# A change to a kernel

A Trainium2 kernel in raw Bass. Each change is traced through the code before it is run; then its result is given, and at the end why.

## The kernel

This version passes the check below. Parts that the changes do not touch are left out, as marked.

~~~python
from contextlib import ExitStack
import numpy as np
import concourse.bass as bass
from concourse import mybir
F32 = mybir.dt.float32
I32 = mybir.dt.int32
U32 = mybir.dt.uint32
ALU = mybir.AluOpType
ACT = mybir.ActivationFunctionType
AX = mybir.AxisListType
P = 128
STOP = 99
class Signal:
    def __init__(self, sem, unit, credit):
        self.sem, self.unit, self.credit = sem, unit, credit
    def at(self, count):
        return count * self.unit + self.credit * self.unit
    def again(self, total):
        return Signal(self.sem, self.unit, self.credit + total)
def build(nc, L0_attn_x, L0_attn_W_pe, L0_attn_b_pe, L0_attn_stt_energy, L0_attn_W_fc, L0_attn_gamma,
# ... lines 21 to 24 left out
    NB, L, D = L0_attn_x.shape
    T = NB * L
    NT = T // P
    TPB = L // P
    K = L0_attn_stt_energy.shape[-1]
    H = L0_attn_stt_energy.shape[1]
    HD = D // H
    HG = 4
    KP = 32
    GP = HG * KP
    NG = H // HG
    PAD = K - 1
    LN_EPS, GN_EPS = 1e-5, 1e-6
    with ExitStack() as ctx:
        def sb(name, *shape, dt=F32):
            return ctx.enter_context(nc.sbuf_tensor(name, list(shape), dt))
        def signal(name, unit=1, credit=0):
# ... lines 42 to 46 left out
        banks = ctx.enter_context(nc.psum_tensor("banks", [P, 8, 512], F32))
        bank = [banks[:, i, :] for i in range(8)]
        X = sb("X", P, NT, D)
        XN = sb("XN", P, NT, D)
        ident = sb("ident", P, P)
        ones = sb("ones", P, P)
# ... lines 53 to 66 left out
        ve = sb("ve", P, NT)
        std = sb("std", P, NT)
# ... lines 69 to 72 left out
        rstd = sb("rstd", P, NT)
        shift = sb("shift", P, NT)
        arena = sb("arena", P, 30000)
        def view(at, *shape, dt=None):
            n = int(np.prod(shape))
            v = arena[:, at:at + n]
            if dt is not None:
                v = v.bitcast(dt)
            if len(shape) == 1:
                return v
            names = "abcdef"[:len(shape)]
            return v.rearrange(f"p ({' '.join(names)}) -> p {' '.join(names)}",
                               **{n: s for n, s in zip(names[1:], shape[1:])})
# ... lines 86 to 92 left out
        wfcT_mm = signal("wfcT_mm")
# ... lines 94 to 148 left out
        rows_in = signal("rows_in")
        shifted_in = [signal(f"shifted_in{s}", 16) for s in range(2)]
        pad_zero = signal("pad_zero")
        gates = signal("gates")
# ... lines 153 to 168 left out
        conv_out = signal("conv_out")
        cvT_mm = signal("cvT_mm")
        cvT_ready = signal("cvT_ready")
        fc = signal("fc")
        res_ready = signal("res_ready")
# ... lines 174 to 183 left out
        logits_shifted = signal("logits_shifted")
        shift_ready = signal("shift_ready")
# ... lines 186 to 221 left out
        silu_ready = signal("silu_ready")
# ... lines 223 to 228 left out
        hqT_mm = signal("hqT_mm", credit=5)
        hqT_ready = signal("hqT_ready", credit=2)
        down_tile = signal("down_tile", credit=2)
        x2_ready = signal("x2_ready", credit=2)
        HID = L1_attn_ttt_gate.shape[1]
# ... lines 234 to 242 stand in the diff
        o5 += 4 * L + NT * NH2
        kTs = view(o5, 2, L)
        qTs = view(o5 + 2 * L, 2, L)
# ... lines 246 to 252 left out
        wide_made = wq_ready.again(1)
        affine_mm = wqT_mm.again(1)
        affine_ready = wqT_ready.again(3)
# ... lines 256 to 263 stand in the diff
        qT_dram = nc.dram_tensor("qT_scratch", (NB, D, L), F32, kind="Internal").ap()
        xT5_mm = xqT_mm.again(NB)
        xT5_ready = xqT_ready.again(NB)
        qkv_mm = gu_mm.again(NT)
        qk_biased = signal("qk_biased")
        v_biased = h_ready.again(NT)
# ... lines 270 to 274 left out
        unit_ready = signal("unit_ready")
# ... lines 276 to 289 left out
        GRAD_SCALE = 2.0 / (T * D)
        NORM_EPS = 1e-7 / GRAD_SCALE
        Wg_ = sb("ttt_gate_w", P, HID)
# ... lines 293 to 309 stand in the diff
        junk = view(o7 + 8 * HID, HID)
        o7 += 9 * HID
        nsA, nsM, nsB, nsC, nsT = (view(o7 + i * 3 * P, 3, P) for i in range(5))
# ... lines 313 to 316 left out
        tt = {k: signal(f"ttt_{k}", credit=5) for k in
              ("a", "sig", "s", "b", "h", "hT_mm", "hT", "pred", "dp", "dpT_mm", "dpT", "dh", "u", "w", "m", "da", "db", "gP", "gG", "gV")}
        k_load = [signal(f"k_load{s}", 16) for s in range(2)]
        ns = {k: signal(f"ns_{k}") for k in
              ("grad", "sq", "ssum", "root", "small", "inv", "gT_mm", "gT", "gram_mm", "A", "A2", "T", "B", "C_mm", "M_mm",
# ... lines 322 to 330 stand in the diff
        f_h = view(5 * L, 2, HC, L)
        pw_mm = signal("pw_mm")
        pw_ready = signal("pw_ready")
# ... lines 334 to 336 left out
        f_hr = signal("f_h", credit=2)
# ... lines 338 to 344 stand in the diff
        FCH = FF // P
        CT = -(-CAP // P)
# ... lines 347 to 351 left out
        w_rt = sb("w_rt", P, NE)
        b_rt = sb("b_rt", P, NE)
        code = sb("code", P, NE)
        NEK = TOPK * NE
# ... lines 356 to 358 left out
        before = sb("before", P, P)
        REGION = NE * CAP
        ROWS = TOPK * REGION
        RW = D + 3
        FR, ZR = 19, 15
        fill = view(25500, FR, RW)
# ... lines 365 to 373 stand in the diff
        OHK = view(o9, NT, NEK)
        o9 += NT * NEK
        gs = view(o9, 13, TPB)
        ge = view(o9 + 13 * TPB, 3, TPB, NE)
# ... lines 378 to 391 left out
        powers = sb("powers", P, 3, 2 * TPB)
# ... lines 393 to 400 stand in the diff
              "xn": ln["out"].again(3 * NT), "put": q_scaled, "counted": q_ready}
# ... lines 402 to 405 left out
        scattered = signal("scattered", 16)
# ... lines 407 to 418 left out
        bT = view(o10, CT * P)
# ... lines 420 to 425 left out
        b1_n = sb("b1_n", NE * FCH, P)
        b1_T = sb("b1_T", P, NE * FCH)
# ... lines 428 to 434 stand in the diff
        bn_load = [qT_saved[s].again(NB // 2) for s in range(2)]
        yo_put = [signal(f"yo_put{s}", 16) for s in range(2)]
        at_ready = qk_biased.again(NT)
        at_summed = sum_sq_ready.again(NB)
        merged = k_ready
        YO_FIRST = 1
# ... lines 441 to 458 left out
        GN_FIRST, LN_FIRST, GN_LAST, LN_LAST, LN3_FIRST, LN3_LAST = range(6)
# ... lines 460 to 478 left out
            v.tensor_scalar(v_e, t1, eps, None, ALU.add).then_inc(ln["ve"].sem, ln["ve"].unit)
# ... lines 480 to 483 left out
            dve.wait_ge(ln["std"].sem, ln["std"].at(CHAIN_OF[r]))
# ... lines 485 to 512 left out
            v.tensor_scalar(v_e, t0, eps, None, ALU.add).then_inc(ln["ve"].sem, ln["ve"].unit)
        def lot_root(act, lot):
            n0, n1 = LOTS[lot]
            act.wait_ge(ln["ve"].sem, ln["ve"].at(3 + lot))
            nc.scalar.activation(std[:, n0:n1], ve[:, n0:n1], ACT.Sqrt).then_inc(ln["std"].sem, ln["std"].unit)
# ... lines 518 to 523 left out
            dve.wait_ge(ln["std"].sem, ln["std"].at(3 + lot))
# ... lines 525 to 550 left out
            act.wait_ge(ln["ve"].sem, ln["ve"].at(CHAIN_OF[r]))
            nc.scalar.activation(std[:, n0:n1], ve[:, n0:n1], ACT.Sqrt).then_inc(ln["std"].sem, ln["std"].unit)
        WQ = w_tmp[:, 0, :].rearrange("p (a b) -> p a b", b=P)
        def weight_levels(dve, part):
# ... lines 555 to 557 left out
            xn, ex, mg, bg = (w_tmp[:, i, :] for i in range(4))
# ... lines 559 to 668 left out
        XB = X[:].rearrange("p (b c) d -> p b (c d)", b=NB)
        XNB = XN[:].rearrange("p (b c) d -> p b (c d)", b=NB)
        @block.sync
        def _(sp):
# ... lines 673 to 675 left out
            def const(dst, src):
                n_consts[0] += 1
                sp.dma_start(dst, src).then_inc(consts_in.sem, consts_in.unit)
            sp.wait_ge(zeroed.sem, zeroed.at(3))
            for half, b in enumerate((b_dyn, b_gate)):
                for j in range(HG):
                    sp.dma_start(b[j * KP:j * KP + K, :], L0_attn_b_pe[half * K:(half + 1) * K].unsqueeze(1)).then_inc(first_in.sem, first_in.unit)
# ... lines 683 to 685 left out
            sp.dma_start(w_fc[:], L0_attn_W_fc).then_inc(first_in.sem, first_in.unit)
# ... lines 687 to 694 stand in the diff
                const(Wv_[:], L1_attn_ttt_val)
                const(Wp_[:], L1_attn_ttt_proj.rearrange("(c p) d -> p c d", p=P))
                const(w_rt[:], L1_ffn_Wg)
# ... lines 698 to 779 left out
                sp.wait_ge(ex["tr"].sem, ex["tr"].at((e - 1) * 3))
# ... lines 781 to 810 left out
        def _(pool):
# ... lines 812 to 861 left out
            pool.iota(slot_at[:], [[P, CT]], base=0, channel_multiplier=1, allow_small_or_imprecise_dtypes=True).then_inc(rt_made.sem, rt_made.unit)
# ... lines 863 to 869 stand in the diff
            def x_beta(b):
# ... lines 871 to 873 left out
                pool.tensor_tensor(out=X[:, b * TPB:(b + 1) * TPB, :], in0=X[:, b * TPB:(b + 1) * TPB, :],
                                   in1=beta[:].unsqueeze(1).to_broadcast([P, TPB, D]), op=ALU.add).then_inc(xbeta_ready.sem, xbeta_ready.unit)
# ... lines 876 to 934 left out
            pool.wait_ge(ln["ve"].sem, ln["ve"].at(3 + LN_LAST))
            pool.tensor_tensor(out=std[:, n0:n1], in0=ve[:, n0:n1], in1=minus_half[:, 0:1].to_broadcast([P, n1 - n0]), op=ALU.pow).then_inc(ln["std"].sem, ln["std"].unit)
# ... lines 937 to 956 left out
            pool.wait_ge(yo_put[1].sem, yo_put[1].at(YO_FIRST))
            with pool.Fori(0, NB) as g:
                pool.tensor_tensor(out=X[:, bass.ds(g * TPB, TPB), :], in0=X[:, bass.ds(g * TPB, TPB), :],
                                               in1=b_proj[:].unsqueeze(1).to_broadcast([P, TPB, D]), op=ALU.add).then_inc(xb_ready.sem, xb_ready.unit)
            pool.memset(fill[:, :, 0:D], 0.0).then_inc(fill_made.sem, fill_made.unit)
            pool.memset(fill[:, :, D + 1:], 0.0)
# ... lines 963 to 968 stand in the diff
            def scatter(a):
                pool.indirect_dma_start(
                    out=buf_dram, out_offset=bass.IndirectOffsetOnAxis(ap=put_at[:, a:a + 1], axis=0),
                    in_=XR[:, a // TOPK, :], in_offset=None, bounds_check=ROWS - 1, oob_is_err=False).then_inc(scattered.sem, scattered.unit)
            pool.wait_ge(filled.sem, filled.at(N_FILLED))
            GA, LATE = TPB * TOPK, 2
            for g in range(1, NB + 2):
                lo, hi = (0 if g <= NB else TPB), (2 * TPB if g >= 2 else TPB)
                if g <= NB:
                    pool.wait_ge(rt["ve"].sem, rt["ve"].at(g))
                if g >= 2:
                    pool.wait_ge(rt["apart"].sem, rt["apart"].at(g - 1))
# ... lines 981 to 983 left out
                if g >= 3:
                    for a in range((g - 2) * GA - LATE, (g - 2) * GA):
                        scatter(a)
                if g >= 2:
                    pool.wait_ge(rt["gated"].sem, rt["gated"].at(3 * (g - 1)))
                    pool.wait_ge(rt["put"].sem, rt["put"].at(g - 1))
                    for a in range((g - 2) * GA, (g - 1) * GA - LATE):
                        scatter(a)
# ... lines 992 to 1011 left out
        def _(act):
# ... lines 1013 to 1207 left out
            for r in range(STEPS):
# ... lines 1209 to 1217 left out
                    nc.scalar.activation(hT[:, q, :], bank[2][:], ACT.Copy).then_inc(tt["hT"].sem, tt["hT"].unit)
# ... lines 1219 to 1225 left out
                for m in range(3):
                    act.wait_ge(ns["grad"].sem, ns["grad"].at(3 * r + m + 1))
                    if 3 * r + m:
                        act.wait_ge(ns["sq"].sem, ns["sq"].at(3 * r + m))
# ... lines 1230 to 1235 stand in the diff
                            act.wait_ge(ns["C_mm"].sem, ns["C_mm"].at(3 * ((NS_ITERS - 1) * r + it) + m + 1))
                            nc.scalar.activation(nsC[:, m, :], bank[4 + m][:, P:2 * P], ACT.Copy).then_inc(ns["C"].sem, ns["C"].unit)
# ... lines 1238 to 1243 left out
                        nc.scalar.activation(nsM[:, m, :], first_power, ACT.Copy).then_inc(ns["M"].sem, ns["M"].unit)
# ... lines 1245 to 1264 stand in the diff
                        z = g * HC + c
                        if c == 2 and g:
                            scaled_tokens(g - 1)
# ... lines 1268 to 1279 stand in the diff
                for j in range(4 * q, min(4 * q + 4, CT)):
                    r = P if j < CT - 1 else CL
                    ins = nc.scalar.activation(yo[0:r, b, j % 4, :], yo[0:r, b, j % 4, :], ACT.Copy, scale=y_gate[0:r, s, j:j + 1])
                ins.then_inc(y_scaled.sem, y_scaled.unit)
            act.wait_ge(ex["b1"].sem, ex["b1"].at(1))
# ... lines 1285 to 1287 left out
                act.wait_ge(ex["b1s"].sem, ex["b1s"].at(e + 1))
# ... lines 1289 to 1299 left out
            act.wait_ge(ex["b1s"].sem, ex["b1s"].at(NE))
# ... lines 1301 to 1310 left out
        def _(pe):
# ... lines 1312 to 1459 left out
            pe.wait_ge(level_step.sem, level_step.at(3 * 2 * NB))
# ... lines 1461 to 1466 stand in the diff
            m.then_inc(affine_mm.sem, affine_mm.unit)
            down(NB - 1, (NB - 1) % 2)
# ... lines 1469 to 1474 stand in the diff
                    pe.wait_ge(xT5_ready.sem, xT5_ready.at(g))
                for j in range(TPB):
                    m = nc.tensor.transpose(bank[0][:, j * P:(j + 1) * P], xs5[:, g % 2, j * P:(j + 1) * P], ident[:])
                m.then_inc(xT5_mm.sem, xT5_mm.unit)
# ... lines 1479 to 1494 left out
            for i in range(NB + 4):
                if i < NB:
                    pe.wait_ge(xT5_ready.sem, xT5_ready.at(i + 1))
                    for j in range(TPB):
                        if j == TPB - 1 and i + 1 < NB:
# ... lines 1500 to 1506 stand in the diff
                    turn_k_back(i - 4)
            pe.wait_ge(v_biased.sem, v_biased.at(NT))
            pe.wait_ge(kB_ready.sem, kB_ready.at(NB))
            pe.wait_ge(qT_ready.sem, qT_ready.at(NB))
            def mm(out_, lhsT, rhs, start=True, stop=True):
                return nc.tensor.matmul(out_, lhsT, rhs, start=start, stop=stop)
            for r in range(STEPS):
# ... lines 1514 to 1536 left out
                    pe.wait_ge(tt["hT"].sem, tt["hT"].at(N))
# ... lines 1538 to 1547 left out
                    pe.wait_ge(tt["hT"].sem, tt["hT"].at(N + 1))
                    pe.wait_ge(tt["dp"].sem, tt["dp"].at(N))
# ... lines 1550 to 1556 left out
                    pe.wait_ge(tt["dp"].sem, tt["dp"].at(N + 1))
# ... lines 1558 to 1597 left out
                mm(bank[0][:, 0:3], ones[:], gsm[:, 0, 0:3]).then_inc(ns["ssum"].sem, ns["ssum"].unit)
                for m in range(3):
                    pe.wait_ge(ns["gT"].sem, ns["gT"].at(3 * r + m + 1))
                    pe.wait_ge(ns["grad"].sem, ns["grad"].at(3 * r + 3))
# ... lines 1602 to 1607 stand in the diff
                        pe.wait_ge(ns["A"].sem, ns["A"].at(z + m + 1))
                        mm(bank[4 + m][:, 0:P], nsA[:, m, :], nsA[:, m, :]).then_inc(ns["A2"].sem, ns["A2"].unit)
                    for m in range(3):
                        pe.wait_ge(ns["B"].sem, ns["B"].at(z + m + 1))
                        if it < NS_ITERS - 1:
                            mm(bank[4 + m][:, P:2 * P], nsA[:, m, :], nsB[:, m, :]).then_inc(ns["C_mm"].sem, ns["C_mm"].unit)
                        if it:
                            mm(bank[m][:, 0:P], nsB[:, m, :], nsM[:, m, :]).then_inc(ns["M_mm"].sem, ns["M_mm"].unit)
                    if it < NS_ITERS - 1:
                        for m in range(3):
                            pe.wait_ge(ns["C"].sem, ns["C"].at(3 * ((NS_ITERS - 1) * r + it) + m + 1))
                            pe.wait_ge(ns["M"].sem, ns["M"].at(z + m + 1))
                            mm(bank[4 + m][:, 3 * P:4 * P], nsB[:, m, :], nsC[:, m, :]).then_inc(ns["A_mm"].sem, ns["A_mm"].unit)
                pe.wait_ge(ns["M"].sem, ns["M"].at(3 * NS_ITERS * (r + 1)))
# ... lines 1622 to 1674 stand in the diff
                    pe.wait_ge(q_load[s].sem, q_load[s].at(g // 2 + 1))
                    for c in range(HC):
                        z = g * HC + c
# ... lines 1678 to 1696 stand in the diff
                pe.wait_ge(merged.sem, merged.at(e + 1))
                for q in range(3):
                    z = 3 * e + q
                    pe.wait_ge(ex["bT"].sem, ex["bT"].at(z + 1 - 2))
# ... lines 1701 to 1703 left out
                    t.then_inc(ex["tr"].sem, ex["tr"].unit)
# ... lines 1705 to 1718 left out
                            pe.wait_ge(ex["bT"].sem, ex["bT"].at(3 * e + q + 1))
# ... lines 1720 to 1731 left out
                        pe.wait_ge(ex["bT"].sem, ex["bT"].at(3 * e + q + 1))
# ... lines 1733 to 1743 left out
                    pe.wait_ge(ex["bT"].sem, ex["bT"].at(1))
# ... lines 1745 to 1747 left out
                t.then_inc(ex["tr"].sem, ex["tr"].unit)
# ... lines 1749 to 1753 left out
            pe.wait_ge(ex["bT"].sem, ex["bT"].at(3 * NE))
        @block.vector
        def _(dve):
# ... lines 1757 to 1929 left out
# ... lines 1930 to 1935 stand in the diff
            lot_rstd(dve, LN3_LAST)
            def bias_qkv(g):
                for j in range(TPB):
# ... lines 1939 to 1945 stand in the diff
# ... lines 1946 to 1950 left out
                nc.vector.tensor_tensor(off, heads, squared, ALU.subtract).then_inc(nrm_step.sem, nrm_step.unit)
# ... lines 1952 to 1958 left out
# ... lines 1959 to 1964 stand in the diff
# ... lines 1965 to 1969 left out
            for r in range(STEPS):
# ... lines 1971 to 1980 left out
                def tile_(n, c):
# ... lines 1982 to 1994 left out
                    TT(t_w[:, q, :], t_sig[:, q, :], t_u[:, q, :], ALU.subtract).then_inc(tt["w"].sem, tt["w"].unit)
# ... lines 1996 to 2002 stand in the diff
# ... lines 2003 to 2030 left out
                        dve.wait_ge(ns["ident"].sem, ns["ident"].at(1))
# ... lines 2032 to 2035 left out
                        nc.vector.scalar_tensor_tensor(out=nsT[:, m, :], in0=nsA[:, m, :], scalar=NS_B, in1=aI[:], op0=ALU.mult, op1=ALU.add).then_inc(ns["T"].sem, ns["T"].unit)
                    for m in range(3):
                        dve.wait_ge(ns["A2"].sem, ns["A2"].at(z + m + 1))
                        dve.wait_ge(ns["T"].sem, ns["T"].at(z + m + 1))
# ... lines 2040 to 2049 left out
            rs = rt["step"]
# ... lines 2051 to 2057 stand in the diff
                ins.then_inc(rs.sem, rs.unit)
# ... lines 2059 to 2068 left out
                TT(powers[:, 0, 0:TPB], gs[:, 5, :], gs[:, 6, :], ALU.add).then_inc(rt["ve"].sem, rt["ve"].unit)
            def normalise_tokens(g):
# ... lines 2071 to 2079 left out
                    dve.wait_ge(rt["xn"].sem, rt["xn"].at(g))
                TT(gs[:, 7, :], gs[:, 5, :], powers[:, 2, 0:TPB], ALU.mult).then_inc(rs.sem, rs.unit)
                dve.wait_ge(rs.sem, rs.at(base + 7))
                v.scalar_tensor_tensor(gs[:, 12, :], gs[:, 8, :], -1.0, gs[:, 7, :], ALU.mult, ALU.mult).then_inc(rt["scale"].sem, rt["scale"].unit)
            def wide(x, n):
                return x.unsqueeze(2).to_broadcast([P, n, NE])
            def choices(g):
# ... lines 2087 to 2119 stand in the diff
                ratio, first, apart = powers[:, 2, TPB:], XR[:, tiles, D + 1], XR[:, tiles, D + 2]
# ... lines 2121 to 2125 left out
                v.scalar_tensor_tensor(apart, ratio, -1.0, first, ALU.add, ALU.mult).then_inc(gt.sem, gt.unit)
            def places(g):
                tiles, ps, base = slice(g * TPB, (g + 1) * TPB), rt["place"], PS * g
# ... lines 2129 to 2136 stand in the diff
                TT(gk[:, 2], gk[:, 1], place_base[:].unsqueeze(1).to_broadcast([P, TPB, NEK]), ALU.add)
                TT(run[:], run[:], gr, ALU.add).then_inc(ps.sem, ps.unit)
                dve.wait_ge(ps.sem, ps.at(base + 2))
                TT(gk[:, 1], gk[:, 0], gk[:, 2], ALU.add).then_inc(ps.sem, ps.unit)
                dve.wait_ge(ps.sem, ps.at(base + 3))
                TT(gk[:, 3], gk[:, 1], oh, ALU.mult).then_inc(ps.sem, ps.unit)
                dve.wait_ge(ps.sem, ps.at(base + 4))
                v.tensor_reduce(gp.rearrange("p c k -> p (c k)"), gk[:, 3].rearrange("p c (k e) -> p (c k) e", e=NE), AX.X, ALU.add).then_inc(ps.sem, ps.unit)
                dve.wait_ge(ps.sem, ps.at(base + 5))
                v.tensor_copy(put_at[:, g * TPB * TOPK:(g + 1) * TPB * TOPK], gp.rearrange("p c k -> p (c k)")).then_inc(rt["put"].sem, rt["put"].unit)
                dve.wait_ge(rt["put"].sem, rt["put"].at(g + 1))
            dve.wait_ge(rt_made.sem, rt_made.at(10))
            for g in range(NB + 2):
                if 1 <= g <= NB:
                    moments(g - 1)
                if g < NB:
                    s = g % 2
                    for c in range(HC):
# ... lines 2155 to 2157 left out
                        if c == 2 and g >= 2:
                            gates_of(g - 2)
                            places(g - 2)
                        dve.wait_ge(f_sr.sem, f_sr.at(z + 1))
                        if c == 0:
# ... lines 2163 to 2171 stand in the diff
                if 1 <= g <= NB:
# ... lines 2173 to 2189 left out
                    dve.wait_ge(ex["tr"].sem, ex["tr"].at(z + 1))
                    dve.wait_ge(ex["h_mm"].sem, ex["h_mm"].at(e * FCH * 3))
                    w = min(4, CT - 4 * q) * P if q < 2 else P + CL
                    v.tensor_copy(bT[:, q * 512:q * 512 + w], bank[(q + s) % 2][:, 0:w]).then_inc(ex["bT"].sem, ex["bT"].unit)
                v.tensor_copy(b1_s[:, s, :], b1_T[:, bass.ds(e * FCH, FCH)]).then_inc(ex["b1s"].sem, ex["b1s"].unit)
# ... lines 2195 to 2219 left out
            dve.wait_ge(ex["b1"].sem, ex["b1"].at(1))
# ... lines 2221 to 2230 left out
                dve.wait_ge(ex["tr"].sem, ex["tr"].at(q + 1))
                v.tensor_copy(bT[:, q * 512:q * 512 + w], bank[q % 2][:, 0:w]).then_inc(ex["bT"].sem, ex["bT"].unit)
            merge_piece(0)
            merge_piece(1)
            v.tensor_copy(b1_s[:, 0, :], b1_T[:, 0:FCH]).then_inc(ex["b1s"].sem, ex["b1s"].unit)
# ... lines 2236 to 2264 left out
    for i, (shape, dtype) in enumerate(_OUTS):
# ... lines 2266 to 2271 left out
~~~

## The check

Each version is built for the chip and then run in the instruction-level simulator with its race detector on. The run must end, and the outputs must be finite and agree with the reference within bounds. A version can fail by a data race, a semaphore race, a deadlock, NaN or inf, wrong values, a read of memory that it has not written, or a refusal by the build. The simulator fills memory that was never written with NaN and refuses most reads of bytes that still belong to an earlier tile.

## Change 1, to the kernel above

~~~diff
--- before.py
+++ after.py
@@ -234,9 +234,11 @@
         HC = HID // P
         NH2 = 2 * H
         QK = view(0, NT, 2 * D)
-        VN = view(2 * T // P * D, NT, D)
-        SQ = view(3 * T // P * D, NT, 2 * D)
-        o5 = 5 * T // P * D
+        NE = L1_ffn_W1.shape[0]
+        VN = view(2 * T // P * D, NT, D + NE)
+        VN_END = 2 * T // P * D + NT * (D + NE)
+        SQ = view(VN_END, NT, 2 * D)
+        o5 = VN_END + 2 * T // P * D
         xs5 = view(o5, 2, L)
         xT5 = view(o5 + 2 * L, 2, L)
         sum_sq = view(o5 + 4 * L, NT * NH2)
@@ -256,8 +258,15 @@
         kB_mm = turned.again(NB)
         kB_ready = cvT_ready.again(NB)
         assert o5 <= 30000, o5
-        w_qkv = sb("w_qkv", P, 3 * D)
-        b_qkv = sb("b_qkv", P, 3 * D)
+        w_qkv = sb("w_qkv", P, 3 * D + NE)
+        b_qkv = sb("b_qkv", P, 3 * D + NE)
+        w_router = w_qkv[:, 3 * D:]
+        router_sums = cvT_mm.again(NB)
+        router_made = conv_out.again(NB)
+        fold_mm = gates.again(NB * NG)
+        folded = rows_in.again(NB)
+        router_x = sb("router_x", P, NT, NE)
+        router_b = sb("router_b", P, NE)
         q_scale, q_bias, k_scale, k_bias = (sb(n, P, HD) for n in ("q_scale", "q_bias", "k_scale", "k_bias"))
         k_dram = nc.dram_tensor("k_scratch", (NB, P, L), F32, kind="Internal").ap()
         kT_dram = nc.dram_tensor("kT_scratch", (NB, D, L), F32, kind="Internal").ap()
@@ -293,17 +302,17 @@
         Wv_ = sb("ttt_val_w", P, HID)
         Wp_ = sb("ttt_proj_w", P, HC, D)
         WpT = sb("ttt_proj_wT", P, HID)
-        o6 = 3 * T // P * D
+        o6 = VN_END
         kT_l = view(0, 2, L)
         k_l = view(2 * L, 2, TPB, P)
         t_sig, t_s, t_u, t_w = (view(4 * L + i * 2 * HID, 2, HID) for i in range(4))
-        hT = view(3 * T // P * D, 2, HID)
-        t_da = view(3 * T // P * D + 2 * HID, 2, HID)
-        t_db = view(3 * T // P * D + 4 * HID, 2, HID)
-        t_h = view(3 * T // P * D + 6 * HID, 2, HID)
-        t_dp = view(3 * T // P * D + 8 * HID, 2, D)
-        t_dpT = view(3 * T // P * D + 8 * HID + 2 * D, 2, D)
-        o7 = 3 * T // P * D + 8 * HID + 4 * D
+        hT = view(VN_END, 2, HID)
+        t_da = view(VN_END + 2 * HID, 2, HID)
+        t_db = view(VN_END + 4 * HID, 2, HID)
+        t_h = view(VN_END + 6 * HID, 2, HID)
+        t_dp = view(VN_END + 8 * HID, 2, D)
+        t_dpT = view(VN_END + 8 * HID + 2 * D, 2, D)
+        o7 = VN_END + 8 * HID + 4 * D
         t_m = view(o7, 2, HID)
         GR = view(o7 + 2 * HID, 3, HID)
         GT = view(o7 + 5 * HID, 3, HC, P)
@@ -322,9 +331,10 @@
                "C", "M", "A_mm", "upd_mm", "upd", "pT_mm", "pT", "ident")}
         wpT_mm = signal("wpT_mm")
         wpT_ready = signal("wpT_ready")
-        w_proj = sb("w_proj", P, D)
+        w_proj = sb("w_proj", P, D + NE)
         b_proj = sb("b_proj", P, D)
-        PW = sb("PW", P, HC, D)
+        PW = sb("PW", P, HC, D + NE)
+        quarter = banks[:, 6:8, :].rearrange("p b (h c) -> p (b h) c", h=2)
         qT_l = view(0, 2, L)
         FRING = 3
         f_s = view(2 * L, FRING, L)
@@ -338,7 +348,7 @@
         f_o = signal("f_o", credit=2)
         xb_ready = signal("xb_ready")
         x3_ready = signal("x3_ready", credit=2)
-        NE, FF = L1_ffn_W1.shape[0], L1_ffn_W1.shape[2]
+        FF = L1_ffn_W1.shape[2]
         TOPK = 2
         ROUTE_PREFIX = 15
         CAP = -(-(12 * T * TOPK) // (10 * NE))
@@ -365,9 +375,10 @@
         zeros = view(25500 + FR * RW, ZR * RW)
         assert o7 <= 25500
         XR = view(17000, NT, RW)
-        xrT = view(17000 + NT * RW, 2, L)
-        o9 = 17000 + NT * RW + 2 * L
-        RS, CS, PS = 7, 11, 5
+        o9 = 17000 + NT * RW
+        RS, CS, PS = 7, 12, 5
+        GL = view(o9, TPB, NE)
+        o9 += TPB * NE
         NA = TOPK * NT
         LG, PR, PR2, EQ, CO = (view(o9 + i * NT * NE, NT, NE) for i in range(5))
         o9 += 5 * NT * NE
@@ -393,8 +404,7 @@
         put_at = sb("put_at", P, NA, dt=U32)
         buf_dram = nc.dram_tensor("expert_in_scratch", (ROWS, RW), F32, kind="Internal").ap()
         out_rows_dram = out.rearrange("b t d -> (b t) d")
-        rt = {"xT_mm": xT5_mm.again(NB), "xT": xT5_ready.again(NB),
-              "mm": fc.again(NB), "logits": res_ready.again(NB), "apart": logits_shifted,
+        rt = {"raw": xT5_mm.again(NB), "lx": xT5_ready.again(NB), "logits": res_ready.again(NB), "apart": logits_shifted,
               "gated": e_exp.again(NB * NG + NT), "step": fp4_step.again(9 + 4 * 2 * NB), "prefix_mm": wqT_mm.again(2),
               "choice": level_step.again(3 * 2 * NB), "place": nrm_step.again(7 * NB), "scale": unit_ready.again(NB),
               "index": wq_ready.again(5), "ve": ln["ve"].again(8), "inv": ln["std"].again(8),
@@ -428,7 +438,7 @@
         b1_s = sb("b1_s", P, 2, FCH)
         b2_b = sb("b2_b", P, NE, D)
         NQ = 4
-        ex = {"b1s": rt["xT"].again(NB), "b1_mm": wfcT_mm.again(1), "b1": silu_ready.again(NT), "tr": hqT_mm.again(NT), "bT": hqT_ready.again(NT),
+        ex = {"b1s": rt["lx"].again(3), "b1_mm": wfcT_mm.again(1), "b1": silu_ready.again(NT), "tr": hqT_mm.again(NT), "bT": hqT_ready.again(NT),
               "h_mm": qkv_mm.again(NT), "gelu": sig_ready.again(NB * NG), "y_mm": down_tile.again(NT), "y": v_biased.again(NT)}
         w_load = [kT_saved[s].again(NB // 2) for s in range(2)]
         PIECES = [(4 * q, min(4 * q + 4, CT)) for q in range(3)]
@@ -687,8 +697,8 @@
             const(gamma[:], L0_attn_gamma.partition_broadcast(P))
             const(beta[:], L0_attn_beta.partition_broadcast(P))
             def later_consts():
-                const(w_qkv[:], L1_attn_qkv_w)
-                const(b_qkv[:], L1_attn_qkv_b.partition_broadcast(P))
+                const(w_qkv[:, 0:3 * D], L1_attn_qkv_w)
+                const(b_qkv[:, 0:3 * D], L1_attn_qkv_b.partition_broadcast(P))
                 for t, v in ((q_scale, L1_attn_qn_scale), (q_bias, L1_attn_qn_bias), (k_scale, L1_attn_kn_scale), (k_bias, L1_attn_kn_bias)):
                     const(t[:], v.partition_broadcast(P))
                 const(Wg_[:], L1_attn_ttt_gate)
@@ -863,7 +873,7 @@
             pool.wait_ge(rt_made.sem, rt_made.at(9))
             pool.affine_select(out=before[:], in_=before[:], compare_op=ALU.is_gt, fill=0.0, base=0,
                                           pattern=[[1, P]], channel_multiplier=-1).then_inc(rt_made.sem, rt_made.unit)
-            pool.dma_start(w_proj[:], L1_attn_proj_w).then_inc(yo_put[0].sem, yo_put[0].unit)
+            pool.dma_start(w_proj[:, 0:D], L1_attn_proj_w).then_inc(yo_put[0].sem, yo_put[0].unit)
             pool.dma_start(b_proj[:], L1_attn_proj_b.partition_broadcast(P)).then_inc(yo_put[1].sem, yo_put[1].unit)
             for s in credited:
                 pool.sem_inc(s.sem, s.unit * s.credit)
@@ -963,6 +973,14 @@
             pool.iota(fill[:, :, D], [[0, FR]], base=T, channel_multiplier=0, allow_small_or_imprecise_dtypes=True).then_inc(fill_made.sem, fill_made.unit)
             pool.memset(zeros, 0.0).then_inc(fill_made.sem, fill_made.unit)
             pool.tensor_scalar(aI[:], ident[:], NS_A, None, ALU.mult).then_inc(ns["ident"].sem, ns["ident"].unit)
+            pool.wait_ge(shift_ready.sem, shift_ready.at(3 + LN3_LAST))
+            pool.wait_ge(v_biased.sem, v_biased.at(NT))
+            pool.tensor_tensor(out=std[:], in0=ve[:], in1=rstd[:], op=ALU.mult).then_inc(rt["lx"].sem, rt["lx"].unit)
+            pool.wait_ge(rt["lx"].sem, rt["lx"].at(1))
+            pool.tensor_tensor(out=router_x[:], in0=VN[:, :, D:], in1=std[:].unsqueeze(2).to_broadcast([P, NT, NE]), op=ALU.mult).then_inc(rt["lx"].sem, rt["lx"].unit)
+            pool.wait_ge(rt["lx"].sem, rt["lx"].at(2))
+            pool.wait_ge(folded.sem, folded.at(3))
+            pool.tensor_tensor(out=router_x[:], in0=router_x[:], in1=router_b[:].unsqueeze(1).to_broadcast([P, NT, NE]), op=ALU.add).then_inc(rt["lx"].sem, rt["lx"].unit)
             pool.wait_ge(ns["upd"].sem, ns["upd"].at(3 * STEPS))
             pool.iota(XR[:, :, D], [[L, NB], [1, TPB]], base=0, channel_multiplier=TPB, allow_small_or_imprecise_dtypes=True).then_inc(ns["ident"].sem, ns["ident"].unit)
             pool.wait_ge(ns["ident"].sem, ns["ident"].at(2))
@@ -1230,6 +1248,12 @@
                     nc.scalar.activation(junk, GR[:, m, :], ACT.Square, accum_out=gsm[:, 0, m:m + 1]).then_inc(ns["sq"].sem, ns["sq"].unit)
                 act.wait_ge(ns["ssum"].sem, ns["ssum"].at(r + 1))
                 nc.scalar.activation(gsm[:, 1, 0:3], bank[0][:, 0:3], ACT.Sqrt).then_inc(ns["root"].sem, ns["root"].unit)
+                if r == 0:
+                    act.wait_ge(fold_mm.sem, fold_mm.at(1))
+                    nc.scalar.activation(junk[:, 0:2 * P], bank[7][:, 0:2 * P], ACT.Copy).then_inc(folded.sem, folded.unit)
+                    act.wait_ge(fold_mm.sem, fold_mm.at(2))
+                    nc.scalar.activation(w_proj[:, D:], bank[7][:, 2 * P:2 * P + NE], ACT.Copy).then_inc(folded.sem, folded.unit)
+                    nc.scalar.activation(router_b[:], bank[7][:, 2 * P + NE:2 * P + 2 * NE], ACT.Copy).then_inc(folded.sem, folded.unit)
                 for it in range(NS_ITERS):
                     for m in range(3):
                         if it < NS_ITERS - 1:
@@ -1245,20 +1269,15 @@
                 act.wait_ge(ns["pT_mm"].sem, ns["pT_mm"].at(r + 1))
                 nc.scalar.activation(Wp_[:].rearrange("p c d -> p (c d)"), bank[7][:], ACT.Copy).then_inc(ns["pT"].sem, ns["pT"].unit)
             act.wait_ge(pw_mm.sem, pw_mm.at(1))
-            nc.scalar.activation(PW[:].rearrange("p c d -> p (c d)"), bank[7][:], ACT.Copy).then_inc(pw_ready.sem, pw_ready.unit)
+            nc.scalar.activation(PW[:], quarter[:, :, 0:D + NE], ACT.Copy).then_inc(pw_ready.sem, pw_ready.unit)
             def scaled_tokens(g):
                 act.wait_ge(rt["scale"].sem, rt["scale"].at(g + 1))
                 for j in range(TPB):
                     n = g * TPB + j
                     ins = nc.scalar.activation(XR[:, n, 0:D], X[:, n, :], ACT.Identity, bias=gs[:, 12, j:j + 1], scale=gs[:, 7, j:j + 1])
                 ins.then_inc(rt["xn"].sem, rt["xn"].unit)
-            def transposed_tokens(g):
-                act.wait_ge(rt["xT_mm"].sem, rt["xT_mm"].at(g + 1))
-                if g >= 2:
-                    act.wait_ge(rt["mm"].sem, rt["mm"].at(g - 1))
-                nc.scalar.activation(xrT[:, g % 2, :], bank[6][:], ACT.Identity).then_inc(rt["xT"].sem, rt["xT"].unit)
             act.wait_ge(ex["b1_mm"].sem, ex["b1_mm"].at(1))
-            nc.scalar.activation(b1_T[:], bank[6][:, 0:NE * FCH], ACT.Copy).then_inc(ex["b1"].sem, ex["b1"].unit)
+            nc.scalar.activation(b1_T[:], bank[0][:, 0:NE * FCH], ACT.Copy).then_inc(ex["b1"].sem, ex["b1"].unit)
             for g in range(NB + 1):
                 if g < NB:
                     for c in range(HC):
@@ -1268,12 +1287,9 @@
                         act.wait_ge(f_ab.sem, f_ab.at(z + 1))
                         if z >= FRING:
                             act.wait_ge(f_hr.sem, f_hr.at(z + 1 - FRING))
-                        if c == HC - 1 and g:
-                            transposed_tokens(g - 1)
                         nc.scalar.activation(f_s[:, z % FRING, :], bank[2 * (z % FRING)][:], ACT.Silu).then_inc(f_sr.sem, f_sr.unit)
                 else:
                     scaled_tokens(g - 1)
-                    transposed_tokens(g - 1)
             def scaled_rows(e, s, q):
                 b = (q + s) % 2
                 act.wait_ge(ex["y"].sem, ex["y"].at(3 * e + q + 1))
@@ -1461,6 +1477,7 @@
             for c in range(HC):
                 m = nc.tensor.transpose(bank[5][:, c * P:(c + 1) * P], Wp_[:, c, :], ident[:])
             m.then_inc(wpT_mm.sem, wpT_mm.unit)
+            nc.tensor.matmul(bank[3][:, 0:NE], ones[:], w_rt[:], start=True, stop=True).then_inc(router_sums.sem, router_sums.unit)
             pe.wait_ge(wide_made.sem, wide_made.at(4))
             for i in range(4):
                 m = nc.tensor.transpose(bank[4][:, i * P:(i + 1) * P], tiled4[:, i, :], ident[:])
@@ -1469,6 +1486,7 @@
             pe.wait_ge(x2_ready.sem, x2_ready.at(NB))
             pe.wait_ge(wpT_ready.sem, wpT_ready.at(1))
             pe.wait_ge(affine_ready.sem, affine_ready.at(1))
+            pe.wait_ge(router_made.sem, router_made.at(2))
             def xT5_transposes(g):
                 pe.wait_ge(ln["out"].sem, ln["out"].at(2 * NT + (g + 1) * TPB))
                 if g:
@@ -1500,7 +1518,7 @@
                             xT5_transposes(i + 1)
                         if i:
                             pe.wait_ge(v_biased.sem, v_biased.at((i - 1) * TPB + j + 1))
-                        nc.tensor.matmul(bank[2 + j][:, 0:3 * D], xT5[:, i % 2, j * P:(j + 1) * P], w_qkv[:], start=True, stop=True).then_inc(qkv_mm.sem, qkv_mm.unit)
+                        nc.tensor.matmul(bank[2 + j][:, 0:3 * D + NE], xT5[:, i % 2, j * P:(j + 1) * P], w_qkv[:], start=True, stop=True).then_inc(qkv_mm.sem, qkv_mm.unit)
                 if 3 <= i < NB + 3:
                     turn_kq(i - 3)
                 if 4 <= i:
@@ -1602,6 +1620,14 @@
                     for c in range(HC):
                         t = mm(bank[4 + m][:, 0:P], GT[:, m, c, :], GT[:, m, c, :], start=c == 0, stop=c == HC - 1)
                     t.then_inc(ns["gram_mm"].sem, ns["gram_mm"].unit)
+                if r == 0:
+                    for i in range(2):
+                        pe.wait_ge(yo_put[i].sem, yo_put[i].at(YO_FIRST))
+                    nc.tensor.transpose(bank[7][:, 0:P], w_proj[:, 0:D], ident[:])
+                    nc.tensor.transpose(bank[7][:, P:2 * P], b_proj[:], ident[:]).then_inc(fold_mm.sem, fold_mm.unit)
+                    pe.wait_ge(folded.sem, folded.at(1))
+                    mm(bank[7][:, 2 * P:2 * P + NE], junk[:, 0:P], w_router)
+                    mm(bank[7][:, 2 * P + NE:2 * P + 2 * NE], junk[:, P:2 * P], w_router).then_inc(fold_mm.sem, fold_mm.unit)
                 for it in range(NS_ITERS):
                     z = 3 * (NS_ITERS * r + it)
                     for m in range(3):
@@ -1622,53 +1648,44 @@
                 for m in range(3):
                     mm(bank[m][:], nsM[:, m, :], GR[:, m, :]).then_inc(ns["upd_mm"].sem, ns["upd_mm"].unit)
                 pe.wait_ge(ns["upd"].sem, ns["upd"].at(3 * r + 3))
+                if r == 0:
+                    pe.wait_ge(folded.sem, folded.at(3))
                 for c in range(HC):
                     t = nc.tensor.transpose(bank[7][:, c * P:(c + 1) * P], WpT[:, c * P:(c + 1) * P], ident[:])
                 t.then_inc(ns["pT_mm"].sem, ns["pT_mm"].unit)
             pe.wait_ge(yo_put[0].sem, yo_put[0].at(YO_FIRST))
             pe.wait_ge(ns["pT"].sem, ns["pT"].at(STEPS))
             for c in range(HC):
-                t = mm(bank[7][:, c * P:(c + 1) * P], WpT[:, c * P:(c + 1) * P], w_proj[:])
+                t = mm(quarter[:, c, 0:D + NE], WpT[:, c * P:(c + 1) * P], w_proj[:])
             t.then_inc(pw_mm.sem, pw_mm.unit)
             def fwd_out(g, s):
                 pe.wait_ge(f_hr.sem, f_hr.at((g + 1) * HC))
                 if g:
-                    pe.wait_ge(rt["xT"].sem, rt["xT"].at(g))
-                else:
-                    pe.wait_ge(ex["b1"].sem, ex["b1"].at(1))
+                    pe.wait_ge(x3_ready.sem, x3_ready.at(g))
+                    pe.wait_ge(rt["raw"].sem, rt["raw"].at(g))
+                if g >= 2:
+                    pe.wait_ge(rt["place"].sem, rt["place"].at(PS * (g - 2) + 1))
                 for j in range(TPB):
                     for c in range(HC):
-                        t = mm(bank[6][:, j * P:(j + 1) * P], f_h[:, s, c, j * P:(j + 1) * P], PW[:, c, :], start=c == 0, stop=c == HC - 1)
+                        t = mm(quarter[:, j, 0:D + NE], f_h[:, s, c, j * P:(j + 1) * P], PW[:, c, :], start=c == 0, stop=c == HC - 1)
                 t.then_inc(f_o.sem, f_o.unit)
             pe.wait_ge(rt_made.sem, rt_made.at(10))
-            nc.tensor.transpose(bank[6][:, 0:NE * FCH], b1_n[:], ident[0:NE * FCH, 0:NE * FCH]).then_inc(ex["b1_mm"].sem, ex["b1_mm"].unit)
-            def transpose_tokens(g):
-                pe.wait_ge(rt["xn"].sem, rt["xn"].at(g + 1))
-                pe.wait_ge(x3_ready.sem, x3_ready.at(g + 1))
-                for j in range(TPB):
-                    t = nc.tensor.transpose(bank[6][:, j * P:(j + 1) * P], XR[:, g * TPB + j, 0:D], ident[:])
-                t.then_inc(rt["xT_mm"].sem, rt["xT_mm"].unit)
-            def router_logits(g):
-                pe.wait_ge(rt["xT"].sem, rt["xT"].at(g + 1))
-                if g:
-                    pe.wait_ge(rt["logits"].sem, rt["logits"].at(g))
-                    pe.wait_ge(rt["place"].sem, rt["place"].at(PS * (g - 1) + 1))
-                for j in range(TPB):
-                    t = mm(bank[7][:, j * NE:(j + 1) * NE], xrT[:, g % 2, j * P:(j + 1) * P], w_rt[:])
-                t.then_inc(rt["mm"].sem, rt["mm"].unit)
+            nc.tensor.transpose(bank[0][:, 0:NE * FCH], b1_n[:], ident[0:NE * FCH, 0:NE * FCH]).then_inc(ex["b1_mm"].sem, ex["b1_mm"].unit)
             def earlier_choices(g):
                 pe.wait_ge(rt["index"].sem, rt["index"].at(g + 1))
+                pe.wait_ge(rt["raw"].sem, rt["raw"].at(min(g + 2, NB)))
                 if g:
                     pe.wait_ge(rt["put"].sem, rt["put"].at(g))
-                at = TPB * NE
-                here = bank[7][:, at:at + TPB * NEK]
+                at = D + NE
+                here = quarter[:, 3, at:at + TPB * NEK]
                 mm(here, before[:], gr.unsqueeze(1).to_broadcast([P, TPB, NEK]), stop=False)
                 mm(here, ones[:], run[:].unsqueeze(1).to_broadcast([P, TPB, NEK]), start=False, stop=False)
                 for j in range(TPB - 1):
                     n = g * TPB + j
-                    t = mm(bank[7][:, at + (j + 1) * NEK:at + TPB * NEK], ident[:], OHK[:, n:n + 1, :].to_broadcast([P, TPB - 1 - j, NEK]), start=False, stop=j == TPB - 2)
+                    t = mm(quarter[:, 3, at + (j + 1) * NEK:at + TPB * NEK], ident[:], OHK[:, n:n + 1, :].to_broadcast([P, TPB - 1 - j, NEK]), start=False, stop=j == TPB - 2)
                 t.then_inc(rt["prefix_mm"].sem, rt["prefix_mm"].unit)
             pe.wait_ge(pw_ready.sem, pw_ready.at(1))
+            pe.wait_ge(ex["b1"].sem, ex["b1"].at(1))
             for g in range(NB + 2):
                 if g < NB:
                     s = g % 2
@@ -1678,19 +1695,12 @@
                         if z >= FRING:
                             pe.wait_ge(f_hr.sem, f_hr.at(z + 1 - FRING))
                         mm(bank[2 * (z % FRING)][:], Wg_[:, c * P:(c + 1) * P], qT_l[:, s, :])
-                        if c == HC - 1 and g:
-                            transpose_tokens(g - 1)
                         mm(bank[2 * (z % FRING) + 1][:], Wv_[:, c * P:(c + 1) * P], qT_l[:, s, :]).then_inc(f_ab.sem, f_ab.unit)
                         if c == 0 and g >= 2:
                             earlier_choices(g - 2)
-                elif g >= 2:
+                    fwd_out(g, s)
+                else:
                     earlier_choices(g - 2)
-                if g == NB:
-                    transpose_tokens(g - 1)
-                if 1 <= g <= NB:
-                    router_logits(g - 1)
-                if g < NB:
-                    fwd_out(g, s)
             pe.wait_ge(rt["put"].sem, rt["put"].at(NB))
             mm(bank[7][:, 0:NE], ones[:], run[:, 0:NE]).then_inc(rt["counted"].sem, rt["counted"].unit)
             def row_transposes(e, s):
@@ -1930,6 +1940,9 @@
             layernorm_stats(X, *LOTS[LN3_FIRST])
             lot_ve(dve, LN3_FIRST, 3 * NT + LOTS[LN3_FIRST][1])
             lot_rstd(dve, LN3_FIRST)
+            nc.vector.memset(b_qkv[:, 3 * D:], 0.0).then_inc(router_made.sem, router_made.unit)
+            dve.wait_ge(router_sums.sem, router_sums.at(1))
+            nc.vector.scalar_tensor_tensor(w_router, bank[3][:, 0:NE], -1.0 / D, w_rt[:], ALU.mult, ALU.add).then_inc(router_made.sem, router_made.unit)
             dve.wait_ge(x2_ready.sem, x2_ready.at(NB))
             layernorm_stats(X, *LOTS[LN3_LAST])
             lot_ve(dve, LN3_LAST, 4 * NT)
@@ -1939,7 +1952,7 @@
                     n = g * TPB + j
                     dve.wait_ge(qkv_mm.sem, qkv_mm.at(n + 1))
                     nc.vector.tensor_tensor(QK[:, n, :], bank[2 + j][:, 0:2 * D], b_qkv[:, 0:2 * D], ALU.add).then_inc(qk_biased.sem, qk_biased.unit)
-                    nc.vector.tensor_tensor(VN[:, n, :], bank[2 + j][:, 2 * D:3 * D], b_qkv[:, 2 * D:3 * D], ALU.add).then_inc(v_biased.sem, v_biased.unit)
+                    nc.vector.tensor_tensor(VN[:, n, :], bank[2 + j][:, 2 * D:3 * D + NE], b_qkv[:, 2 * D:3 * D + NE], ALU.add).then_inc(v_biased.sem, v_biased.unit)
             def unit(g):
                 heads = sum_sq[:, g * TPB * NH2:(g + 1) * TPB * NH2]
                 root, m0, r0, squared, off, r_sq = (nrm[:, g % 2, k, :] for k in range(6))
@@ -1959,6 +1972,7 @@
                 dve.wait_ge(qk_squared.sem, qk_squared.at(g + 1))
                 v = QK[:, g * TPB:(g + 1) * TPB, :].rearrange("p c (h d) -> p c h d", d=HD)
                 nc.vector.tensor_tensor(v, v, heads.rearrange("p (a b) -> p a b", a=TPB).unsqueeze(3).to_broadcast([P, TPB, NH2, HD]), ALU.mult).then_inc(unit_ready.sem, unit_ready.unit)
+            dve.wait_ge(router_made.sem, router_made.at(2))
             for i in range(NB + 2):
                 if i < NB:
                     bias_qkv(i)
@@ -1996,7 +2010,7 @@
                     dve.wait_ge(tt["w"].sem, tt["w"].at(N + 1))
                     TT(t_m[:, q, :], t_w[:, q, :], bank[1][:], ALU.mult).then_inc(tt["m"].sem, tt["m"].unit)
                     dve.wait_ge(tt["pred"].sem, tt["pred"].at(N + 1))
-                    TT(t_dp[:, q:q + 1, :], bank[3][:, 0:P].unsqueeze(1), VN[:, bass.ds(n, 1), :], ALU.subtract).then_inc(tt["dp"].sem, tt["dp"].unit)
+                    TT(t_dp[:, q:q + 1, :], bank[3][:, 0:P].unsqueeze(1), VN[:, bass.ds(n, 1), 0:D], ALU.subtract).then_inc(tt["dp"].sem, tt["dp"].unit)
                 by_tiles(dve, tile_)
                 last_da(NT - 1, NT - 1)
                 last_db(NT - 1, NT - 1)
@@ -2051,7 +2065,11 @@
             def moments(g):
                 base = RS * g
                 dve.wait_ge(f_o.sem, f_o.at(g + 1))
-                TT(XB[:, g, :], bank[6][:], XB[:, g, :], ALU.add).then_inc(x3_ready.sem, x3_ready.unit)
+                tiles = slice(g * TPB, (g + 1) * TPB)
+                TT(X[:, tiles, :], quarter[:, :, 0:D], X[:, tiles, :], ALU.add).then_inc(x3_ready.sem, x3_ready.unit)
+                if g == 0:
+                    dve.wait_ge(rt["lx"].sem, rt["lx"].at(3))
+                TT(GL, quarter[:, :, D:D + NE], router_x[:, tiles, :], ALU.add).then_inc(rt["raw"].sem, rt["raw"].unit)
                 dve.wait_ge(x3_ready.sem, x3_ready.at(g + 1))
                 for j in range(TPB):
                     ins = v.bn_stats(g_stats[:, j, :], X[:, g * TPB + j, :])
@@ -2087,33 +2105,35 @@
                 tiles, cs, base = slice(g * TPB, (g + 1) * TPB), rt["choice"], CS * g
                 lg, best, pr2 = LG[:, tiles, :], ROW[:, 0, tiles], ge[:, 2]
                 codes = code[:].unsqueeze(1).to_broadcast([P, TPB, NE])
-                dve.wait_ge(rt["mm"].sem, rt["mm"].at(g + 1))
-                TT(lg, bank[7][:, 0:TPB * NE].rearrange("p (c e) -> p c e", e=NE),
-                   b_rt[:].unsqueeze(1).to_broadcast([P, TPB, NE]), ALU.add).then_inc(rt["logits"].sem, rt["logits"].unit)
+                dve.wait_ge(rt["raw"].sem, rt["raw"].at(g + 1))
+                dve.wait_ge(rt["scale"].sem, rt["scale"].at(g + 1))
+                TT(ge[:, 0], GL, wide(gs[:, 7, :], TPB), ALU.mult).then_inc(cs.sem, cs.unit)
+                dve.wait_ge(cs.sem, cs.at(base + 1))
+                TT(lg, ge[:, 0], b_rt[:].unsqueeze(1).to_broadcast([P, TPB, NE]), ALU.add).then_inc(rt["logits"].sem, rt["logits"].unit)
                 dve.wait_ge(rt["logits"].sem, rt["logits"].at(g + 1))
                 v.tensor_reduce(best, lg, AX.X, ALU.max).then_inc(cs.sem, cs.unit)
-                dve.wait_ge(cs.sem, cs.at(base + 1))
+                dve.wait_ge(cs.sem, cs.at(base + 2))
                 TT(ge[:, 0], lg, wide(best, TPB), ALU.is_equal).then_inc(cs.sem, cs.unit)
-                dve.wait_ge(cs.sem, cs.at(base + 2))
+                dve.wait_ge(cs.sem, cs.at(base + 3))
                 TT(ge[:, 1], ge[:, 0], codes, ALU.mult).then_inc(cs.sem, cs.unit)
-                dve.wait_ge(cs.sem, cs.at(base + 3))
+                dve.wait_ge(cs.sem, cs.at(base + 4))
                 v.tensor_reduce(gs[:, 10, :], ge[:, 1], AX.X, ALU.max).then_inc(cs.sem, cs.unit)
-                dve.wait_ge(cs.sem, cs.at(base + 4))
+                dve.wait_ge(cs.sem, cs.at(base + 5))
                 TT(OHK[:, tiles, 0:NE], ge[:, 1], wide(gs[:, 10, :], TPB), ALU.is_equal).then_inc(cs.sem, cs.unit)
-                dve.wait_ge(cs.sem, cs.at(base + 5))
+                dve.wait_ge(cs.sem, cs.at(base + 6))
                 v.scalar_tensor_tensor(out=pr2, in0=OHK[:, tiles, 0:NE], scalar=-1e30, in1=lg, op0=ALU.mult, op1=ALU.add).then_inc(cs.sem, cs.unit)
-                dve.wait_ge(cs.sem, cs.at(base + 6))
+                dve.wait_ge(cs.sem, cs.at(base + 7))
                 v.tensor_reduce(gs[:, 9, :], pr2, AX.X, ALU.max).then_inc(cs.sem, cs.unit)
-                dve.wait_ge(cs.sem, cs.at(base + 7))
+                dve.wait_ge(cs.sem, cs.at(base + 8))
                 TT(powers[:, 1, TPB:], gs[:, 9, :], best, ALU.subtract).then_inc(rt["apart"].sem, rt["apart"].unit)
                 TT(ge[:, 0], pr2, wide(gs[:, 9, :], TPB), ALU.is_equal).then_inc(cs.sem, cs.unit)
-                dve.wait_ge(cs.sem, cs.at(base + 8))
+                dve.wait_ge(cs.sem, cs.at(base + 9))
                 TT(ge[:, 1], ge[:, 0], codes, ALU.mult).then_inc(cs.sem, cs.unit)
-                dve.wait_ge(cs.sem, cs.at(base + 9))
+                dve.wait_ge(cs.sem, cs.at(base + 10))
                 v.tensor_reduce(gs[:, 11, :], ge[:, 1], AX.X, ALU.max).then_inc(cs.sem, cs.unit)
-                dve.wait_ge(cs.sem, cs.at(base + 10))
+                dve.wait_ge(cs.sem, cs.at(base + 11))
                 TT(OHK[:, tiles, NE:], ge[:, 1], wide(gs[:, 11, :], TPB), ALU.is_equal).then_inc(cs.sem, cs.unit)
-                dve.wait_ge(cs.sem, cs.at(base + 11))
+                dve.wait_ge(cs.sem, cs.at(base + 12))
                 v.tensor_reduce(gr, OHK[:, tiles, :].rearrange("p c e -> p e c"), AX.X, ALU.add).then_inc(rt["index"].sem, rt["index"].unit)
             def gates_of(g):
                 tiles, gt = slice(g * TPB, (g + 1) * TPB), rt["gated"]
@@ -2129,8 +2149,8 @@
                 oh = OHK[:, tiles, :]
                 dve.wait_ge(rt["prefix_mm"].sem, rt["prefix_mm"].at(g + 1))
                 dve.wait_ge(rt["index"].sem, rt["index"].at(g + 1))
-                at = TPB * NE
-                pos = bank[7][:, at:at + TPB * NEK].rearrange("p (c e) -> p c e", e=NEK)
+                at = D + NE
+                pos = quarter[:, 3, at:at + TPB * NEK].rearrange("p (c e) -> p c e", e=NEK)
                 v.tensor_scalar(gk[:, 0], pos, float(CAP), 1e6, ALU.is_ge, ALU.mult)
                 TT(gk[:, 1], pos, place_sign[:].unsqueeze(1).to_broadcast([P, TPB, NEK]), ALU.mult).then_inc(ps.sem, ps.unit)
                 dve.wait_ge(ps.sem, ps.at(base + 1))
@@ -2163,9 +2183,9 @@
                             dve.wait_ge(f_o.sem, f_o.at(g + 1 - 2))
                         TT(f_h[:, s, c, :], f_s[:, z % FRING, :], bank[2 * (z % FRING) + 1][:], ALU.mult).then_inc(f_hr.sem, f_hr.unit)
                 elif g == NB:
+                    places(g - 2)
                     normalise_tokens(g - 1)
                     gates_of(g - 2)
-                    places(g - 2)
                 else:
                     places(g - 2)
                     gates_of(g - 2)
~~~

### Trace

1. The hunks in order.
- Views: `VN` widens to D+NE, and everything based at `3*T//P*D` moves to `VN_END`.
- `w_qkv`/`b_qkv` gain NE columns; `router_sums`, `router_made`, `fold_mm`, `folded` continue old semaphores; `router_x`, `router_b` are new.
- `w_proj` and `PW` gain NE columns; `quarter` views banks 6-7 as four 256-column pieces.
- `xrT` is dropped, `GL` added, CS becomes 12; `xT_mm`, `xT`, `mm` go and `raw`, `lx` come; `b1s` starts from `lx.again(3)`.
- DMA destinations are sliced.
- Pool builds `router_x`; ACT copies the fold; ACT and PE lose the token transposes, and PE also loses the logits matmul; `b1` goes through bank 0.
- PE gains the column sums (bank 3) and the fold (bank 7), wider QKV and `fwd_out`; the prefix moves to `quarter[:, 3, D+NE:]`.
- DVE centres the router weights, adds `GL` in `moments`, rewrites `choices`, and reorders g == NB.

2. Sizes. `bank[0][:, j*P]` with 512 columns gives TPB=4, L=512; the old flat copy of `Wp_` from `bank[7][:]` gives HC=4, D=128. NT and NE are not printed; NT=32, NE=8 serve as an example. Then `VN` is 8192 to 12544, o7 begins at 17152 and the five `ns` views end at 23680 plus unseen lines, against 25500. o9 shrinks by 1024 and grows by 32. SBUF growth is about 1.3 KB; its total cannot be formed. The piece `128+8+4*16=200` fits 256 columns, and QKV's 392 fits 512.

3. Router weights. PE writes `bank[3][:, 0:NE]` and increments `router_sums`; DVE waits for 1, reads it as the only PSUM input, and increments `router_made` to 2. PE waits `router_made.at(2)` before `qkv` writes bank 3, which closes the later side. Bank 3's earlier users, and the totals of `cvT_mm` and `conv_out`, are in left-out lines. `w_rt` is loaded after `Wp_` on the same constants signal; the wait is unseen.

4. Does DVE waiting `router_sums` lock with PE? PE issues that matmul before `down(NB-1, ...)`, while DVE previously waited next for `x2_ready.at(NB)`, which needs that `down`. The new wait asks for less, so no cycle appears.

5. The fold at r=0. PE has waited `ns["gT"]` and `ns["grad"].at(3*r + 3)` for every m, so bank 7's visible predecessors are gone. PE transposes, `fold_mm`=1; ACT copies to `junk`, `folded`=1; PE multiplies, `fold_mm`=2; ACT copies `w_proj[:, D:]` and `router_b`, `folded`=3. PE waits 3 before `ns["pT_mm"]` reuses bank 7. The next `Square` into `junk` follows ACT's wait for `fold_mm` 2. Algebra: `junk` holds the transpose of W, so the product is W times the router. Correct.

6. Pool: `router_x`. `ve*rstd` is the standard deviation, which turns the normalised projection back into x2 times the centred weights. The three steps wait `lx` 1, 2 and `folded` 3; DVE waits `lx` 3 before use. PE passed `xT5_ready.at(NB)` before `v_biased` reached NT, so the reused semaphore is ordered. `GL` then uses `gs[:, 7]`, with `scale` waited. Values look right.

7. Banks 6-7 in the loop. At g=0 `fwd_out` fills quarters 0-3, columns 0:136; each accumulation over c ends before the next `start`. At g=1 it waits `x3_ready` 1 and `raw` 1. At g=2 `earlier_choices(0)` waits `raw.at(2)`, so DVE has finished reading group 1; `fwd_out(2)` waits `place.at(1)`, whose increment follows both reads of `pos`. Per the Trainium skill's PSUM page, guarding is by bank and quadrant; these waits guard bank 7 as a whole. At g=NB the count is `min(NB, NB)`, and at NB+1 again NB, both reached. No cycle: `moments(g-1)` opens DVE's trip g.

8. Counts in `choices`: twelve increments of `cs` per trip, from the new multiply to the last `OHK`, with waits base+1 to base+12. CS=12 agrees. `ge[:, 0]` is consumed before `is_equal` overwrites it, through `logits` and base+2. `GL` is single, but `choices(g)` runs before `moments(g+1)` and its read is waited for.

9. `b1` in bank 0: PE waits `ex["b1"].at(1)` before the loop writes bank 0. Closed. `PW` reads `quarter` across two banks, which the Trainium skill's advanced-details page allows in one instruction.

10. Removed blocks carry waits. `transpose_tokens` waited `rt["xn"].at(g + 1)`, and its product reached DVE by `xT`, `mm`, and `choices` with `rt["mm"].at(g + 1)`. Does anything else order ACT's `XR[:, n, 0:D]` write before Pool's `in_=XR[:, a // TOPK, :]`? The remaining visible wait on `xn` is in `normalise_tokens`: `rt["xn"].at(g)`.

11. Middle trips, Pool g: the scatter reads group g-2 and needs `xn.at(g-1)`. DVE's `normalise_tokens(g-1)` waits exactly `xn.at(g-1)`; its place in trip g below NB is left out. At trip g=NB, `places(NB-2)` now precedes it, but `gates_of(NB-2)` follows it, and Pool waits `gated.at(3*(g - 1))`. That trip is closed.

12. Last trip, Pool g=NB+1: the scatter reads group NB-1 and needs `xn.at(NB)`. There is no `normalise_tokens(NB)`. DVE runs `places(NB-1)` and `gates_of(NB-1)`. `places` depends on `prefix_mm`, and PE's `earlier_choices(NB-1)` waits `index`, `raw`, `put`. `index` comes from `choices(NB-1)`, which now waits `raw` and `scale`. `scale` is what releases ACT's `scaled_tokens(NB-1)`, not its end. The printed scatter waits are `gated.at(3*NB)` and `put.at(NB)`. Neither passes through ACT's completion of `xn`=NB on the printed lines.

13. Could a hidden line close it? `gates_of` has five hidden lines between its setup and final write, about the room its two earlier `gated` steps and their waits need. Pool's three hidden lines 981-983 sit between the pow's waits and the scatters, where the power belongs; they are unchanged, and the old code needed no `xn` wait there because of the removed chain. Engines are independent per the Trainium skill's overview, so the likely long delay does not order ACT's write against the DMA read.

14. Weighing. Arithmetic, counters and bank reuse close. The remaining fault is the lost `xn` ordering for the final group: ACT writes `XR` rows that Pool's indirect DMA reads, with no visible edge. Unseen users of bank 3 are a lesser risk. A data race is the forecast, unless an unseen Pool wait covers `xn`.

Verdict before the run: it fails with a data race (chance of passing: 30 in 100).

### Result

The version failed with a data race.

~~~text
RaceCondition: Single-core race (core 0)
READ(arena) without proper synchronization with prior op WRITE(arena) which is Activation instruction #759, but this READ is only synchronized with Activation instructions through #758. The current op is SDMA packets on SWDGE queue 0 (qPoolDynamic) engines 0,1,2,3,4,5,6,7,8,9,10,11,12,13,14,15 (#58 on engine 0).
Prior Instruction I-3149 : ACT Activation wait:S[unit_ready]>=16 out=[dt.float32@arena_set+20668:[[30000, 128], [1, 128]]] in=[dt.float32@X_set+3584:[[4096, 128], [1, 128]], dt.float32@arena_set+23064:[[30000, 128], [1, 1]], dt.float32@arena_set+23044:[[30000, 128], [1, 1]], 0] func=ActivationFunctionType.Identity 
Current Instruction I-1403 :  PL DMACopy out=[dt.float32@expert_in_scratch_set:[[131, 19664], [1, 131]]] in=[dt.float32@arena_set+20668:[[30000, 128], [1, 131]], dt.uint32@put_at_set+56:[[64, 128], [1, 1]], R[Pool_val_19663_1401]] queue=qPoolDynamic mode=Copy oob_is_err=False cce_op=AluOpType.bypass single_packet=False ant_dge_precooked=False  update:S[scattered]+=16
~~~

## Trying a fix

Step 12 found it. Arena offset 20668 is 17000 + 28*131, so the read is `scatter(56)` and WRITE #759 is the first tile of `scaled_tokens(7)`. Pool can wait on `xn` itself; waiting `xn` at g-1 before each group's scatters also covers that group's late ones.

~~~diff
--- before.py
+++ after.py
@@ -1006,4 +1006,5 @@
                     pool.wait_ge(rt["gated"].sem, rt["gated"].at(3 * (g - 1)))
                     pool.wait_ge(rt["put"].sem, rt["put"].at(g - 1))
+                    pool.wait_ge(rt["xn"].sem, rt["xn"].at(g - 1))
                     for a in range((g - 2) * GA, (g - 1) * GA - LATE):
                         scatter(a)
~~~

ACT increments `xn` on the fourth tile of group g-2, and Pool now waits for that before its scatters read the rows. The increment needs only `scale` at g-1, whose power Pool made a trip earlier, so no cycle appears. No count changes. Later work behind `scattered` inherits the edge. The remaining risk is a hidden reuse of `gs`, `X` or bank 6 that relied on the removed token chain, or wrong values not yet compared. Chance of passing: 77 in 100.

The patched version passed the check.

The run confirms that Pool lacked the `xn` edge; the patched version was not run on a chip. The patch cures the fault and gives up no part of the change, only the chance to scatter a group's early rows before ACT finishes its four. The wait is needed on the last trip; a DVE wait for `xn.at(NB)` before the last `gates_of` would also serve. "The increment needs only `scale`" is false: ACT is in order, so its earlier `f_ab` and `f_hr` waits must pass too.

## Why change 1 failed

Before the change, `transpose_tokens` held `pe.wait_ge(rt["xn"].sem, rt["xn"].at(g + 1))`, and `xT_mm`, `xT`, `mm`, `choices` and `index` carried that edge on to `put`, which Pool waits on. The deciding rule is the Trainium skill's overview: engines run in parallel and only semaphores order them, and unsynchronised access to the same memory is a real hazard. A chip could scatter stale rows (not run).

The trace in hindsight. The forecast of a data race was right, and step 12 decided it. That step leaves `apart.at(NB)` out of the printed waits of the trip; `choices` increments it after waiting on `scale`, so it does not report ACT's end either. The result confirms the example sizes of step 2: `gs` begins at 21192+32+1280+512 = 23016, so `gs[:, 7, 0]` is 23044, which gives NE=8. Step 13's doubt is settled: no hidden line supplied the edge for the last group. Step 11 rested on left-out lines for g below NB, and the reported pair does not test them. Step 3's doubt about unseen bank 3 users rested on left-out lines too, and the patched version passed the check.

To carry over. When a change removes a consumer block, list every wait inside it and, for each buffer so guarded, find the edge that still orders its writer before its other readers, on the last trip as well, where a wait covering only earlier groups does not reach.
